# A change to a kernel

A Trainium2 kernel in raw Bass for eight cores. Each change is traced through the code before it is run; then its result is given, and at the end why.

## The inputs

From the reference program:

~~~python
kernel_name = 'mk_conv_seq_d4_conv_nchw192_r4_0d51c8'
~~~

The reference program's inputs, by name, type and shape, before any split over the cores:

~~~text
x: float32 [8, 48, 16, 16]
L0_conv_norm1_g: float32 [48]
L0_conv_norm1_b: float32 [48]
L0_conv_qkv_w: float32 [144, 48]
L0_conv_qkv_b: float32 [144]
L0_conv_proj_w: float32 [48, 48]
L0_conv_proj_b: float32 [48]
L0_conv_rpb_table: float32 [225, 6]
L0_conv_temperature: float32 [6, 1, 1]
L0_conv_norm2_g: float32 [48]
L0_conv_norm2_b: float32 [48]
L0_conv_fc1_w: float32 [192, 48]
L0_conv_fc1_b: float32 [192]
L0_conv_fc2_w: float32 [48, 192]
L0_conv_fc2_b: float32 [48]
L1_conv_gamma: float32 [48]
L1_conv_beta: float32 [48]
L1_conv_w_qkv: float32 [144, 48]
L1_conv_w_dw: float32 [144, 1, 3, 3]
L1_conv_b_dw: float32 [144]
L1_conv_w_proj: float32 [48, 48]
L1_conv_temperature: float32 [8, 1, 1]
L2_conv_x_proj_weight: float32 [4, 38, 48]
L2_conv_dt_projs_weight: float32 [4, 48, 6]
L2_conv_dt_projs_bias: float32 [4, 48]
L2_conv_A_logs: float32 [192, 16]
L2_conv_Ds: float32 [192]
L2_conv_ln_g: float32 [1, 48, 1, 1]
L2_conv_ln_b: float32 [1, 48, 1, 1]
L3_conv_norm1_g: float32 [48]
L3_conv_norm1_b: float32 [48]
L3_conv_w_sed: float32 [16, 48, 48]
L3_conv_proj_w: float32 [48, 48]
L3_conv_proj_b: float32 [48]
L3_conv_norm2_g: float32 [48]
L3_conv_norm2_b: float32 [48]
L3_conv_fc1_w: float32 [48, 192]
L3_conv_fc1_b: float32 [192]
L3_conv_fc2_w: float32 [192, 48]
L3_conv_fc2_b: float32 [48]
~~~

## The kernel

This version passes the check below. Parts that the changes do not touch are left out, as marked.

~~~python
from contextlib import ExitStack
import numpy as np
import concourse.bass as bass
import concourse.mybir as mybir
F32 = mybir.dt.float32
F32R = mybir.dt.float32r
BF16 = mybir.dt.bfloat16
I32 = mybir.dt.int32
ALU = mybir.AluOpType
ACT = mybir.ActivationFunctionType
AX = mybir.AxisListType
CORES = 8
C = 48
SIDE = 16
TOK = SIDE * SIDE
HT = TOK // 2
HB = 64
R = HB + C
ONE = C
EPS = 1e-5
WS = 8
WT = WS * WS
# ... lines 23 to 25 left out
AVW = 2 * D0 + 2
TOPK_DROP = 100.0
HID = 4 * C
HM = 64
# ... lines 30 to 33 left out
PROWS = SIDE + 2
QKV = 3 * C
TAP_PARTS = [((dy, 0), (dy, 2)) for dy in range(3)] + [((0, 1), (1, 1)), ((2, 1), None)]
TAP_AT = [(0, dy) for dy in range(3)] + [(1, 0), (1, 2)]
NTP = len(TAP_PARTS)
QPLACE = (slice(0, 3), slice(3, 6, 2), slice(4, 5))
KPLACE = (slice(2, 5), slice(0, 6, 5), slice(1, 2))
NPLACE = 6 * D1
SIDE_AT = H1 * HB
SHIFT = KPLACE[0].start * D1
NST, RDT, KDIR = 16, 6, 4
DB = 8
EB = C // DB
CB = 2
NCB = EB // CB
NCHUNK = KDIR * NCB
POS = 16
NWIN = TOK // POS
JP = POS // 2
POOL_JP = 3
DVE_JP = JP - POOL_JP
SIGNED_ORDER = (0, 5, 1, 2, 6, 3, 4, 7)
def column_map(parts):
    at, out = 0, {}
    for name, n in parts:
        out[name] = (at, n)
        at += n
    return out, at
GROUPS = {
# ... lines 63 to 74 left out
ROWS = {g: RDT + 1 if g == "step" else 128 for g in GROUPS}
MAPS = {g: column_map(parts) for g, parts in GROUPS.items()}
PLACE = {name: (g, *MAPS[g][0][name]) for g, parts in GROUPS.items() for name, _ in parts}
GAMMAS = ("a_g1", "a_g2", "b_g", "c_g", "d_g1", "d_g2")
def build(nc, drams, out):
    ctx = ExitStack()
    with ctx:
        def sb(name, shape, dt=F32):
            return ctx.enter_context(nc.sbuf_tensor(name, shape, dt))
        def sem(name):
            return ctx.enter_context(nc.semaphore(name))
# ... lines 86 to 88 left out
        def w(name, rows=slice(0, R), part=0, n=None):
            g, at, size = PLACE[name]
            n = size if n is None else n
            return tiles[g][rows, at + part * n:at + (part + 1) * n]
        ident = w("ident", all_rows)
# ... lines 94 to 174 left out
        NB = 4
# ... lines 176 to 186 left out
        bank = [ctx.enter_context(nc.psum_tensor(f"bank{i}", [128, 512], F32)) for i in range(8)]
        S = {name: sem(name) for name in (
# ... lines 189 to 194 left out
            "spread_act spread_dve v1_copied s1_mm s1_max mx_hi mx_mid less_mm less_copied s2_mm exp1 av1_mm v1_zeroed v1_ones "
            "av1_copied sums_mm rden1_set normed1 proj1_mm l1_out wd_mm wd_set z_mm xdup_mm xdup_set bc_mm bc_copied z_abs z_relu "
            "z_exp z_kept z_lost z_log z_sum ln_one_set delta_set du_set late_lost late_sum delta_late du_late dl_up dl_done dl_rep "
            "du_rep decay_set drive_set state_set weighed_set last_weighed y_mm img3_dve img3_act img3_pool signed_dve signed_pool "
            "sed_mm sed_gelu proj3_mm fc1b_mm gelu3 fc2b_mm out_set "
        ).split()}
        N = {n: sem(f"norm_{n}") for n in "cent sq var root root2 unit step scaled out".split()}
        class Norm:
            def __init__(self, number, cent, var, width=HT):
                self.at, self.cent, self.var = number + 1, bank[cent][0:R, 0:width], bank[var][0:R, 0:width]
                self.n = slice(0, width)
                self.gamma = halved[:, number:number + 1]
                self.centred = (S["y_mm"], NCHUNK) if number == 3 else (N["cent"], number + (number < 3))
        Y, DL_BANK, DU_BANK = 1, (6, 2, 3), (7, 0)
        NDL = len(DL_BANK)
        norm0, norm0b, norm1 = Norm(0, 0, 1), Norm(1, 0, 1), Norm(2, 0, 1)
        norm2, norm3, norm3b = Norm(3, Y, 0), Norm(4, 2, 3), Norm(5, 6, 7)
        def norm_variance(pe, n):
            pe.wait_ge(N["sq"], n.at)
            pe.matmul(n.var, w("avg"), sq[:, n.n], start=True, stop=True).then_inc(N["var"], 1)
        def norm_scalar(act, n, squares=True):
            if squares:
                act.wait_ge(*n.centred)
                act.activation(sq[:, n.n], n.cent, ACT.Square).then_inc(N["sq"], 1)
            act.wait_ge(N["var"], n.at)
            act.activation(root[:, n.n], n.var, ACT.Abs_reciprocal_sqrt, bias=w("eps")).then_inc(N["root"], 1)
            act.wait_ge(N["root"], n.at)
            act.activation(root2[:, n.n], root[:, n.n], ACT.Square).then_inc(N["root2"], 1)
        def norm_squares(dve, n):
            dve.wait_ge(*n.centred)
            dve.tensor_copy(cent_sb[:, n.n], n.cent).then_inc(S["cent_copied"], 1)
            dve.wait_ge(S["cent_copied"], 1)
            dve.tensor_tensor(sq[:, n.n], n.cent, cent_sb[:, n.n], ALU.mult).then_inc(N["sq"], 1)
        def norm_vector(dve, n):
            dve.wait_ge(N["root"], n.at)
            dve.tensor_tensor(unit[:, n.n], n.cent, root[:, n.n], ALU.mult).then_inc(N["unit"], 1)
            dve.wait_ge(N["root2"], n.at)
            dve.scalar_tensor_tensor(out=step[:, n.n], in0=n.var, scalar=EPS, in1=root2[:, n.n],
                                     op0=ALU.add, op1=ALU.mult).then_inc(N["step"], 1)
            dve.wait_ge(N["unit"], n.at)
            dve.wait_ge(N["step"], n.at)
            dve.scalar_tensor_tensor(out=scaled[:, n.n], in0=step[:, n.n], scalar=-3.0, in1=unit[:, n.n],
                                     op0=ALU.add, op1=ALU.mult).then_inc(N["scaled"], 1)
            dve.wait_ge(N["scaled"], n.at)
        def norm_out(dve, n, dst, beta):
            norm_vector(dve, n)
            dve.tensor_scalar(dst, scaled[:, n.n], n.gamma, w(beta), ALU.mult, ALU.add).then_inc(N["out"], 1)
        KEYS_FIRST = (1, 0)
        def own_cols(t):
            return slice(t * HT, (t + 1) * HT)
        def heads(ap):
            return ap.rearrange("p (h m) -> p h m", h=H0)
        def by_window(ap):
            return ap.rearrange("p (j r c) -> p r j c", j=2, r=WS)
        def by_row(ap):
            return ap.rearrange("p (r j c) -> p r j c", j=2, r=WS)
        def transposed(ap):
            return ap.rearrange("p (h w) -> p w h", h=SIDE)
        def tap_view(part, m):
            copy, dy = TAP_AT[part]
            at = dy * SIDE + m * HT
            return xp[tap_rows(part), copy, at:at + HT]
        def tap_rows(part):
            return slice(0, R) if TAP_PARTS[part][1] else slice(0, C)
        def place_image(half, copy, upper):
            dy, dx = ((1, 1), (1, -1)) [upper] if copy == 0 else ((1, 0), (0, 0))[upper]
            at = (half * WS + dy) * SIDE
            dst = xp[half_rows[upper], copy, at:at + HT].rearrange("p (r w) -> p r w", w=SIDE)
            src = scaled[half_rows[half], 0:HT].rearrange("p (r w) -> p r w", w=SIDE)
            return dst[:, :, max(dx, 0):SIDE + min(dx, 0)], src[:, :, max(-dx, 0):SIDE - max(dx, 0)]
        def skewed(m):
            at = m * 2 * SIDE_AT
            return wide[:, at:at + 2 * (SIDE_AT + SHIFT)].rearrange("p (s x) -> p s x", s=2)[:, :, 0:SIDE_AT] \
                .rearrange("p s (h x) -> p s h x", h=H1)[:, :, :, QPLACE[0].start * D1:QPLACE[0].stop * D1]
        def placed(m, side, place):
            at = (2 * m + side) * SIDE_AT
            return wide[:, at:at + SIDE_AT].rearrange("p (h x) -> p h x", h=H1)[:, :, 0:NPLACE].rearrange("p h (n d) -> p h n d", d=D1)[:, :, place, :]
        def pair_block(m, side, hp):
            at = (2 * m + side) * SIDE_AT + hp * 128
            return wide[:, at:at + 128]
        def q_at(h):
            return qk_st[h % 2 * HB:(h % 2 + 1) * HB, h // 2, 0, :]
        def q_less_at(h):
            return q_less[h % 2 * HB:(h % 2 + 1) * HB, h // 2, :]
        def k_at(h):
            return qk_st[h % 2 * HB:(h % 2 + 1) * HB, h // 2, 1, :]
        def by_head(ap):
            return ap.rearrange("p (s h d) -> p s h d", s=2, h=H1)
        S2_BANK = (1, 2, 3)
        AV1, LESS = 4, 0
        def v1_cells(m, ones):
            first, width, n = ((0, HB + D1, D1), (C, HB + 1, 1))[ones]
            return v1[:, m, first:first + H1 * width].rearrange("p (h x) -> p h x", x=width)[:, :, 0:n]
        def chunk(n):
            return n // NCB, n % NCB
        NSHARED = 2
        def decay_at(n):
            return bank[DL_BANK[n % NDL]]
        def reset_column(n):
            return TOK - (n // NCB >= 2)
        def weigh_states(engine, n, part=slice(0, CB)):
            return engine.tensor_tensor(weighed[:, n % NB, part, :], state[:, n % NB, part, :],
                                        rep[:, n // NCB, 1, :].unsqueeze(1).to_broadcast([128, part.stop - part.start, TOK]), ALU.mult)
        def of_parity(src, z, by_column):
            return src.rearrange("p (w h) -> p h w", w=SIDE)[:, :, z::2] if by_column else src[:, z::2]
        MIX_DVE, MIX_ACT, MIX_POOL = ((0, 0), (1, 0)), ((0, 1),), ((1, 1),)
        def place_mix(z, upper):
            dst = xn3[half_rows[upper], :, :].rearrange("p (a b z) n -> p z b a n", a=4, b=2)[:, 1 - z if upper else z]
            return dst, scaled[half_rows[z], 0:HT].rearrange("p (b a n) -> p b a n", b=2, a=4)
        def slots(jp, k3):
            j = 2 * jp
            half = (k3 ^ (j >> 3)) * (POS // 2)
            v = signed[:, jp, half:half + POS // 2, :].rearrange("p (a b z) n -> p a b (z n)", a=2, b=2)
            return v[:, ::-1 if j >> 2 & 1 else 1, ::-1 if j >> 1 & 1 else 1, :]
        def numbers(side):
            return wide[:, 0:4 * SIDE_AT].rearrange("p (m s h x) -> p m s h x", m=2, s=2, h=H1)[:, :, side, :, NPLACE:NPLACE + 2]
        FILLS = (
# ... lines 312 to 314 left out
        NZERO = len(FILLS)
        IMG_DVE = ((0, 0, 0), (1, 0, 0), (0, 0, 1), (1, 0, 1))
        IMG_ACT = ((0, 1, 0), (1, 1, 0))
        IMG_POOL = ((0, 1, 1), (1, 1, 1))
        block = ctx.enter_context(nc.Block())
        @block.sync
        def _(sync):
            for g in ("first", "qk", "window", "conv", "step", "scan", "mix"):
                sync.dma_start(tiles[g][:, :], drams[g]).then_inc(S[f"{g}_in"], 16)
            sync.wait_ge(S["out_set"], 1)
            sync.dma_start(out, o_sb[:, :]).then_inc(S["out_stored"], 16)
            sync.wait_ge(S["out_stored"], 16)
        @block.tensor
        def _(pe):
            def keep_clock(products, free):
                for _ in range(products):
                    pe.matmul(bank[free][:, :], idle[:, :], idle[:, :].unsqueeze(1).to_broadcast([128, 4, 128]), start=True, stop=True)
# ... lines 332 to 338 left out
            def shift(beta):
                return w(beta).to_broadcast([R, HT])
# ... lines 341 to 367 left out
            for biased in range(2):
# ... lines 369 to 372 left out
                for t in range(2):
                    o = bank[5 + t if not biased else (2, 4)[t]]
                    if biased:
                        pe.matmul(o[:, 0:S0W], ident, w("a_rpb", all_rows), start=True, stop=False)
# ... lines 377 to 383 left out
            pe.matmul(bank[1][0:R, R:2 * R], w("d_wpT"), w("centre"), start=True, stop=True).then_inc(S["fold_mm"], 1)
            for m in range(HB3):
                mm = pe.matmul(bank[3][:, m * R:(m + 1) * R], w("a_w2T", part=m, n=128), w("centre"), start=True, stop=True)
            mm.then_inc(S["fold_mm"], 1)
            for t in range(2):
                keep_clock((14, 2)[t], 0)
                if t:
                    pe.wait_ge(S["folded"], 3)
                pe.wait_ge(S["prob_exp"], t + 1)
                for hp in range(HP0):
                    mm = pe.transpose(bank[(7, 0)[t]][:, hp * 128:(hp + 1) * 128], prob0[:, t, hp * 128:(hp + 1) * 128], ident)
                mm.then_inc(S["prob_T"], 1)
            for t in range(2):
                keep_clock(1, 3)
                pe.wait_ge(S["prob_Tc"], t + 1)
                for u in range(2):
                    for hp in range(HP0):
                        mm = pe.matmul(bank[(1, 3)[t]][u * WT:(u + 1) * WT, hp * AVW:(hp + 1) * AVW],
                                       probT0[:, t, hp * 128 + u * WT:hp * 128 + (u + 1) * WT], vj[:, u, t, hp, :], start=True, stop=True)
                mm.then_inc(S["av_mm"], 1)
            pe.wait_ge(S["xnb_set"], 1)
            pe.matmul(norm0b.cent, w("centre"), xnb[:, :], start=True, stop=False)
            keep_clock(2, 7)
            pe.wait_ge(S["av_normed"], 2)
            pe.transpose(bank[5][0:R, 0:HT], on0[:, :], ident).then_inc(S["o_T"], 1)
            keep_clock(2, 7)
            pe.wait_ge(S["o_copied"], 1)
            pe.matmul(norm0b.cent, a_wp_c[:, :], ao0[:, :], start=False, stop=True).then_inc(N["cent"], 1)
            pe.matmul(bank[6][0:R, 0:HT], w("a_wp"), ao0[:, :], start=True, stop=True).then_inc(S["proj_mm"], 1)
            keep_clock(1, 7)
            norm_variance(pe, norm0b)
            for m in range(HB3):
                pe.matmul(bank[2][:, m * HT:(m + 1) * HT], w("a_w1", part=m, n=128), shift("a_b2"), start=m == 0, stop=False)
            keep_clock(2, 7)
            pe.wait_ge(S["a_w1_set"], 1)
            pe.wait_ge(N["scaled"], 2)
            for m in range(HB3):
                mm = pe.matmul(bank[2][:, m * HT:(m + 1) * HT], a_w1_g[:, m * 128:(m + 1) * 128], scaled[:, 0:HT], start=False, stop=m == HB3 - 1)
            mm.then_inc(S["fc1_mm"], 1)
            pe.wait_ge(S["x2b_set"], 1)
            pe.matmul(norm1.cent, w("centre"), by_window(x2b[:, :]), start=True, stop=False)
            keep_clock(2, 7)
            pe.wait_ge(S["gelu_set"], 1)
            for m in range(HB3):
                mm = pe.matmul(norm1.cent, a_w2_c[:, m * R:(m + 1) * R], by_window(hid[:, m * HT:(m + 1) * HT]), start=False, stop=m == HB3 - 1)
            mm.then_inc(N["cent"], 1)
            for m in range(HB3):
                mm = pe.matmul(bank[5][0:R, 0:HT], w("a_w2", all_rows, m, R), by_window(hid[:, m * HT:(m + 1) * HT]), start=m == 0, stop=m == HB3 - 1)
            mm.then_inc(S["fc2_mm"], 1)
            norm_variance(pe, norm1)
            keep_clock(9, 7)
            pe.wait_ge(S["wc_set"], 1)
            pe.wait_ge(S["bias_t_set"], 1)
            for m in range(2):
                pe.matmul(bank[2 + m][:, 0:QKV], one_row[:, :], bias_t[:, :], start=True, stop=False)
            keep_clock(2, 6)
            pe.wait_ge(S["img_dve"], len(IMG_DVE))
            pe.wait_ge(S["img_act"], len(IMG_ACT))
            pe.wait_ge(S["img_pool"], len(IMG_POOL))
            for m in range(2):
                for part in range(NTP):
                    mm = pe.matmul(bank[2 + m][:, 0:QKV], tap_view(part, m), wc[tap_rows(part), part, :], start=False, stop=part == NTP - 1)
                mm.then_inc(S["conv_mm"], 1)
            keep_clock(3, 0)
            pe.wait_ge(S["ident_b_set"], 1)
            for m in range(2):
                pe.wait_ge(S["k_ones"], 1)
                pe.wait_ge(S["split3"], m + 1)
                for hp in range(HP1):
                    for side in range(2):
                        at = (side * 2 + m) * 64
                        mm = pe.transpose(bank[4 + hp][:, at:at + 64].bitcast(BF16), pair_block(m, side, hp), ident_b[:, :])
                    if m:
                        mm.then_inc(S["spread_mm"], 1)
            for h in range(H1):
                if h == 0:
                    pe.wait_ge(S["spread_dve"], 1)
                elif h == 2:
                    pe.wait_ge(S["v1_copied"], 2)
                    pe.wait_ge(S["spread_act"], 1)
                elif h >= 4:
                    pe.wait_ge(S["spread_act"], max(h // 2, h - 4))
                for n in range(2):
                    mm = pe.matmul(bank[h][:, n * TOK:(n + 1) * TOK], q_at(h)[:, n * 128:(n + 1) * 128], k_at(h), start=True, stop=True)
                mm.then_inc(S["s1_mm"], 1)
            def weigh(h):
                pe.wait_ge(S["exp1"], h + 1)
                if h == 0:
                    pe.wait_ge(S["v1_ones"], 2)
                    pe.wait_ge(S["s1_max"], AV1 + 1)
                for m in range(2):
                    for n in range(2):
                        mm = pe.matmul(bank[AV1][n * HB:(n + 1) * HB, 0:HT], v1[:, m, h * HB:(h + 1) * HB], prob1[:, h % 3, m, n * HT:(n + 1) * HT],
                                       start=h == 0 and m == 0, stop=h == H1 - 1 and m == 1)
                mm.then_inc(S["av1_mm"], 1)
            def less_maximum(g):
                pe.wait_ge(S["mx_mid"], g + 1)
                if g:
                    pe.wait_ge(S["less_copied"], g)
                for m in range(2):
                    at = (2 * g + m) * 64
                    mm = pe.transpose(bank[LESS][:, at:at + 64].bitcast(BF16), pair_block(m, 0, g), ident_b[:, :])
                mm.then_inc(S["less_mm"], 1)
            for h in range(H1):
                if h % HG1 == 0:
                    g = h // HG1
                    if h == 0:
                        less_maximum(0)
                        keep_clock(2, S2_BANK[0])
                    pe.wait_ge(S["less_copied"], g + 1)
                if h < 3:
                    pe.wait_ge(S["s1_max"], S2_BANK[h] + 1)
                else:
                    pe.wait_ge(S["exp1"], h - 2)
                for m in range(2):
                    mm = pe.matmul(bank[S2_BANK[h % 3]][:, m * TOK:(m + 1) * TOK], k_at(h)[:, m * 128:(m + 1) * 128], q_less_at(h), start=True, stop=True)
                mm.then_inc(S["s2_mm"], 1)
                if h == 1:
                    less_maximum(1)
                    keep_clock(2, S2_BANK[2])
                elif h in (3, 5):
                    less_maximum(h // HG1 + 1)
                if 2 <= h < H1 - HG1:
                    weigh(h - 2)
            for h in range(H1 - HG1 - 2, H1):
                weigh(h)
            pe.wait_ge(S["s1_max"], H1)
            keep_clock(2, 6)
            pe.wait_ge(S["av1_copied"], 1)
            pe.matmul(bank[5][0:R, 0:HT], w("headrep", all_rows), av1[:, :], start=True, stop=True).then_inc(S["sums_mm"], 1)
            keep_clock(4, 6)
            pe.wait_ge(S["normed1"], 1)
            pe.matmul(bank[7][0:R, 0:HT], w("b_wp"), on1[:, :], start=True, stop=True).then_inc(S["proj1_mm"], 1)
            def step_sizes(pair):
                for half in range(2):
                    mm = pe.matmul(bank[pair][0:R, half * HT:(half + 1) * HT], wdt[:, half, pair, 0:R], xb[:, :], start=True, stop=True)
                mm.then_inc(S["z_mm"], 1)
            def replicate_bc(d):
                for which in range(2):
                    for half in range(2):
                        at = which * TOK + half * HT
                        mm = pe.matmul(bank[2 + d][:, at:at + HT], wrep[:, (2 * half + which) * KDIR + d, :, :].rearrange("p a n -> p (a n)"),
                                       xb[:, :], start=True, stop=True)
                mm.then_inc(S["bc_mm"], 1)
            keep_clock(3, 6)
            pe.wait_ge(S["l1_out"], 1)
            step_sizes(0)
            for half in range(2):
                mm = pe.matmul(bank[7][0:R, half * HT:(half + 1) * HT], w("doubler", part=half, n=R), xb[:, :], start=True, stop=True)
            mm.then_inc(S["xdup_mm"], 1)
            pe.wait_ge(S["wrep_set"], 1)
            step_sizes(1)
            for d in range(KDIR):
                replicate_bc(d)
            def replicate(n):
                d, q = chunk(n)
                for which in range(2):
                    if q == 0:
                        pe.wait_ge(S["dl_done"], 2 * d + which + 1)
                    if which:
                        if n >= 2:
                            pe.wait_ge(S["drive_set"], n - 1)
                        else:
                            pe.wait_ge(S[("xdup_set", "z_relu")[n]], 1)
                    elif n >= NDL:
                        pe.wait_ge(S["state_set"], n - NDL + 1)
                    elif n:
                        pe.wait_ge(S["bc_copied"], n)
                    to = bank[DU_BANK[n % 2]] if which else decay_at(n)
                    for i in range(CB):
                        e = q * CB + i
                        mm = pe.matmul(to[:, i * TOK:(i + 1) * TOK], selr[:, e * 128:(e + 1) * 128],
                                       (dl_hl, du_hl)[which][:, d, :], start=True, stop=True)
                    if not which:
                        at = reset_column(n)
                        mm = pe.matmul(to[:, at:at + 1], idle[:, :], idle[:, 0:1], start=True, stop=True)
                    mm.then_inc(S[("dl_rep", "du_rep")[which]], 1)
            def sum_states(n):
                d, q = chunk(n)
                pe.wait_ge(S["weighed_set"], n + 1)
                for i in range(CB):
                    if i and n >= NCHUNK - NSHARED:
                        pe.wait_ge(S["last_weighed"], n - (NCHUNK - NSHARED) + 1)
                    for z in range(2):
                        mm = pe.matmul(bank[Y][z * HB:(z + 1) * HB, 0:HT], w("selc", all_rows, q * CB + i, HB), of_parity(weighed[:, n % NB, i, :], z, d % 2),
                                       start=False, stop=n == NCHUNK - 1 and i == CB - 1)
                mm.then_inc(S["y_mm"], 1)
            pe.wait_ge(S["selr_set"], 1)
            replicate(0)
            replicate(1)
            pe.wait_ge(S["z_relu"], 2)
            pe.wait_ge(S["skip_set"], 1)
            keep_clock(2, Y)
            for z in range(2):
                for half in range(2):
                    own = slice(half * HT // 2, (half + 1) * HT // 2)
                    pe.matmul(bank[Y][z * HB:(z + 1) * HB, own], skip[:, half * HB:(half + 1) * HB], xb[:, z::2], start=half == 0, stop=False)
            for n in range(NCHUNK):
                if n + 2 < NCHUNK:
                    replicate(n + 2)
                if n >= 2:
                    sum_states(n - 2)
            sum_states(NCHUNK - 2)
            sum_states(NCHUNK - 1)
            keep_clock(1, 2)
            norm_variance(pe, norm2)
            pe.matmul(norm3.cent, w("centre"), shift("c_b"), start=True, stop=False)
            keep_clock(7, 4)
            pe.wait_ge(S["centre_set"], 1)
            pe.wait_ge(N["scaled"], 4)
            for b in range(2):
                mm = pe.matmul(bank[2][0:R, b * HT // 2:(b + 1) * HT // 2], centre_g[:, :],
                               scaled[:, 0:HT].rearrange("p (i a j b) -> p b a i j", i=4, a=4, j=4)[:, b], start=False, stop=b == 1)
            mm.then_inc(N["cent"], 1)
            keep_clock(1, 4)
            norm_variance(pe, norm3)
            keep_clock(4, 4)
            pe.wait_ge(N["out"], 2)
            for to, half_weights in ((bank[5], lambda z: ident[0:R, z * HB:(z + 1) * HB]), (bank[6], lambda z: w("centre2", part=z, n=HB))):
                for high in range(2):
                    for z in range(2):
                        for b in range(2):
                            pe.matmul(to[high * HB:(high + 1) * HB, 0:HT].rearrange("p (a b z n) -> p b z a n", a=2, b=2, z=2)[:, b, z], half_weights(z),
                                      xc[:, :].rearrange("p (i h a j b) -> p h b a i j", i=4, h=2, a=2, j=4)[:, high, b], start=z == 0 and b == 0, stop=False)
            keep_clock(4, 7)
            pe.wait_ge(S["mix_in"], 16)
            for jp in SIGNED_ORDER:
                if jp < DVE_JP:
                    pe.wait_ge(S["signed_dve"], jp + 1)
                else:
                    pe.wait_ge(S["signed_pool"], jp - DVE_JP + 1)
                for k3 in range(2):
                    mm = pe.matmul(bank[4][k3 * HB:(k3 + 1) * HB, 0:HT], w("wsed", part=jp, n=HB), slots(jp, k3), start=jp == SIGNED_ORDER[0], stop=jp == SIGNED_ORDER[-1])
            mm.then_inc(S["sed_mm"], 1)
            keep_clock(1, 2)
            pe.wait_ge(S["sed_gelu"], 1)
            pe.matmul(norm3b.cent, d_wp_c[:, :], z3[:, :], start=False, stop=True).then_inc(N["cent"], 1)
            pe.matmul(bank[5][0:R, 0:HT], w("d_wp"), z3[:, :], start=False, stop=True).then_inc(S["proj3_mm"], 1)
            keep_clock(1, 2)
            norm_variance(pe, norm3b)
            for m in range(HB3):
                pe.matmul(bank[0][:, m * HT:(m + 1) * HT], w("d_w1", part=m, n=128), shift("d_b2"), start=m == 0, stop=False)
            keep_clock(2, 2)
            pe.wait_ge(S["d_w1_set"], 1)
            pe.wait_ge(N["scaled"], 6)
            for m in range(HB3):
                mm = pe.matmul(bank[0][:, m * HT:(m + 1) * HT], d_w1_g[:, m * 128:(m + 1) * 128], scaled[:, 0:HT], start=False, stop=m == HB3 - 1)
            mm.then_inc(S["fc1b_mm"], 1)
            keep_clock(3, 2)
            pe.wait_ge(S["gelu3"], 1)
            for m in range(HB3):
                mm = pe.matmul(bank[1][0:R, 0:HT], w("d_w2", all_rows, m, R), hid3[:, m * HT:(m + 1) * HT], start=m == 0, stop=m == HB3 - 1)
            mm.then_inc(S["fc2b_mm"], 1)
        @block.scalar
        def _(act):
            act.preload_act_table(ACT.Abs_reciprocal_sqrt)
            act.wait_ge(S["first_in"], 16)
            norm_scalar(act, norm0)
            for i, t in enumerate(KEYS_FIRST):
                act.wait_ge(S["qk_mm"], i + 1)
                act.activation(qk_sq[:, own_cols(t)], bank[2 + 4 * t][0:R, 0:HT], ACT.Square).then_inc(S["qk_squared"], 1)
            for i, t in enumerate(KEYS_FIRST):
                act.wait_ge(S["len_floor"], i + 1)
                act.activation(qk_root[:, own_cols(t)], qk_len[:, own_cols(t)], ACT.Abs_reciprocal_sqrt).then_inc(S["len_root"], 1)
                act.wait_ge(S["len_root"], i + 1)
                act.activation(qk_root2[:, own_cols(t)], qk_root[:, own_cols(t)], ACT.Square).then_inc(S["len_root2"], 1)
            act.wait_ge(S["tmask_set"], 1)
            act.wait_ge(S["qk_normed"], 1)
            for h in (4, 5):
                a = act.activation(kx[:, h, :], qk_n[:, HT:TOK], ACT.Copy, scale=tmask[:, h:h + 1])
            a.then_inc(S["kx_odd"], 1)
            act.wait_ge(S["v_mm"], 1)
            act.wait_ge(S["zeroed"], 3)
            act.activation(vj[:, :, :, :, :].rearrange("p u t h d -> p (u t h) d")[:, :, 0:2 * D0],
                           bank[4][:, 0:4 * C].rearrange("p (g d) -> p g d", d=2 * D0), ACT.Copy).then_inc(S["v_copied"], 1)
            act.preload_act_table_set("natural_log_exp_and_others")
            act.wait_ge(S["wd_mm"], 1)
            act.activation(wdt[:, :, :, :].rearrange("p a b n -> p (a b n)"), bank[0][0:R, :], ACT.Copy).then_inc(S["wd_set"], 1)
            act.wait_ge(S["window_in"], 16)
            act.activation(ident_b[:, :], ident, ACT.Copy).then_inc(S["ident_b_set"], 1)
            act.wait_ge(S["scan_in"], 16)
            act.activation(a_col[:, :], w("c_alog", all_rows), ACT.Exp).then_inc(S["a_exp"], 1)
            act.wait_ge(S["zeroed"], NZERO)
            act.activation(ln_one[:, :], on1[0:R, 0:1], ACT.Ln, bias=1.0).then_inc(S["ln_one_set"], 1)
            act.wait_ge(S["fold_mm"], 1)
            act.activation(a_wp_c[:, :], bank[1][0:R, 0:R], ACT.Copy).then_inc(S["folded"], 1)
            act.activation(d_wp_c[:, :], bank[1][0:R, R:2 * R], ACT.Copy).then_inc(S["folded"], 1)
            act.wait_ge(S["fold_mm"], 2)
            act.activation(a_w2_c[:, :], bank[3][:, 0:HB3 * R], ACT.Copy).then_inc(S["folded"], 1)
            for t in range(2):
                act.wait_ge(S["row_max"], t + 1)
                if t == 0:
                    for h in range(H0):
                        a = act.activation(prob0[:, t, h * WT:(h + 1) * WT], logit[:, t, h, :], ACT.Exp, bias=nmx0[:, t, h:h + 1])
                    a.then_inc(S["prob_exp"], 1)
                else:
                    act.wait_ge(S["logit_less"], 1)
                    act.activation(prob0[:, t, :], logit[:, t, :, :].rearrange("p h m -> p (h m)"), ACT.Exp).then_inc(S["prob_exp"], 1)
            for t in range(2):
                act.wait_ge(S["prob_T"], t + 1)
                act.activation(probT0[:, t, :], bank[(7, 0)[t]][:, 0:S0W], ACT.Copy).then_inc(S["prob_Tc"], 1)
            act.preload_act_table(ACT.Abs_reciprocal_sqrt)
            act.wait_ge(S["o_T"], 1)
            act.activation(ao0[:, :], bank[5][0:R, 0:HT], ACT.Copy).then_inc(S["o_copied"], 1)
            norm_scalar(act, norm0b)
            act.preload_act_table(ACT.Gelu)
            act.wait_ge(S["fc1_mm"], 1)
            act.activation(hid[:, :], bank[2][:, 0:HB3 * HT], ACT.Gelu).then_inc(S["gelu_set"], 1)
            act.preload_act_table(ACT.Abs_reciprocal_sqrt)
            norm_scalar(act, norm1)
            act.wait_ge(S["conv_in"], 16)
            act.wait_ge(N["scaled"], 3)
            for half, copy, upper in IMG_ACT:
                dst, src = place_image(half, copy, upper)
                act.activation(dst, src, ACT.Identity, scale=halved[half_rows[half], 2:3], bias=w("b_b", half_rows[half])).then_inc(S["img_act"], 1)
            act.preload_act_table_set("natural_log_exp_and_others")
            for m in range(2):
                act.wait_ge(S["conv_mm"], m + 1)
                act.activation(skewed(m).rearrange("p s h (n d) -> p s h n d", d=D1),
                               by_head(bank[2 + m][:, 0:2 * C]).unsqueeze(3).to_broadcast([128, 2, H1, 3, D1]), ACT.Copy).then_inc(S["split1"], 1)
                act.wait_ge(S["res1"], m + 1)
                act.activation(placed(m, 0, QPLACE[1]), by_head(cres[:, m, :])[:, 0].unsqueeze(2).to_broadcast([128, H1, 2, D1]), ACT.Copy).then_inc(S["split2_q"], 1)
            act.wait_ge(S["v1_zeroed"], 1)
            for m in range(2):
                act.activation(v1_cells(m, 0), bank[2 + m][:, 2 * C:QKV].rearrange("p (h d) -> p h d", d=D1), ACT.Copy).then_inc(S["v1_copied"], 1)
            for hp in range(1, HP1):
                act.wait_ge(S["spread_mm"], hp + 1)
                act.activation(qk_st[:, hp, :, :].rearrange("p s n -> p (s n)"), bank[4 + hp][:, 0:TOK].bitcast(BF16), ACT.Copy).then_inc(S["spread_act"], 1)
            def copy_less(g):
                act.wait_ge(S["less_mm"], g + 1)
                act.activation(q_less[:, g, :], bank[LESS][:, g * 128:(g + 1) * 128].bitcast(BF16), ACT.Copy).then_inc(S["less_copied"], 1)
            copy_less(0)
            for h in range(H1):
                act.wait_ge(S["s2_mm"], h + 1)
                if h >= 3:
                    act.wait_ge(S["av1_mm"], h - 2)
                act.activation(prob1[:, h % 3, :, :].rearrange("p m n -> p (m n)"), bank[S2_BANK[h % 3]][:, :], ACT.Exp).then_inc(S["exp1"], 1)
                if h in (0, 2, 4):
                    copy_less(h // 2 + 1)
            act.wait_ge(S["av1_mm"], H1)
            act.activation(av1[:, :], bank[AV1][:, 0:HT], ACT.Copy).then_inc(S["av1_copied"], 1)
            def soft_exp(p):
                act.wait_ge(S["z_mm"], p + 1)
                act.activation(zabs[:, p, :], bank[p][0:R, 0:TOK], ACT.Abs).then_inc(S["z_abs"], 1)
                act.wait_ge(S["z_abs"], p + 1)
                act.activation(zexp[:, p, :], zabs[:, p, :], ACT.Exp, scale=-1.0).then_inc(S["z_exp"], 1)
            def soft_log(p):
                act.wait_ge(S["z_exp"], p + 1)
                act.activation(zlog[:, p, :], zexp[:, p, :], ACT.Ln, bias=1.0).then_inc(S["z_log"], 1)
            def copy_bc(d):
                act.wait_ge(S["bc_mm"], d + 1)
                src, dst = bank[2 + d][:, :], rep[:, d, :, :].rearrange("p a n -> p (a n)")
                if d % 2:
                    src = src.rearrange("p (a h w) -> p a w h", a=2, h=SIDE)
                    dst = dst.rearrange("p (a w h) -> p a w h", a=2, h=SIDE)
                act.activation(dst, src, ACT.Copy).then_inc(S["bc_copied"], 1)
            def upper_bits(d):
                for which in range(2):
                    act.wait_ge(S[("delta_set", "du_set")[which] if d < 2 else ("delta_late", "du_late")[which]], 1)
                    rows = half_rows[d % 2]
                    src, dst = (delta, du)[which][rows, d // 2, :], (dl_hl, du_hl)[which][rows, d, :]
                    if d % 2:
                        src, dst = transposed(src), dst.rearrange("p (w h) -> p w h", w=SIDE)
                    act.activation(dst, src, ACT.Copy).then_inc(S["dl_up"], 1)
            def decays(n):
                d, q = chunk(n)
                act.wait_ge(S["dl_rep"], n + 1)
                at = reset_column(n)
                for i, part in enumerate((slice(0, at), slice(at + 1, CB * TOK))):
                    e = d * EB + q * CB + i
                    a = act.activation(decay_at(n)[:, part], decay_at(n)[:, part], ACT.Exp, scale=a_col[:, e:e + 1])
                a.then_inc(S["decay_set"], 1)
            soft_exp(0)
            act.wait_ge(S["xdup_mm"], 1)
            act.activation(x_dup[:, :], bank[7][0:R, 0:TOK], ACT.Copy).then_inc(S["xdup_set"], 1)
            soft_log(0)
            soft_exp(1)
            copy_bc(0)
            soft_log(1)
            upper_bits(0)
            upper_bits(1)
            act.wait_ge(S["a_neg"], 1)
            for n in range(NCHUNK):
                decays(n)
                if n < KDIR - 1:
                    copy_bc(n + 1)
                if n in (3, 4):
                    upper_bits(n - 1)
            act.preload_act_table(ACT.Abs_reciprocal_sqrt)
            norm_scalar(act, norm2)
            norm_scalar(act, norm3)
            act.wait_ge(S["mix_in"], 16)
            act.wait_ge(N["scaled"], 5)
            act.wait_ge(S["zeroed"], NZERO)
            for z, upper in MIX_ACT:
                dst, src = place_mix(z, upper)
                act.activation(dst, src, ACT.Identity, scale=halved[half_rows[z], 4:5], bias=w("d_b1", half_rows[z])).then_inc(S["img3_act"], 1)
            act.preload_act_table(ACT.Gelu)
            act.wait_ge(S["sed_mm"], 1)
            act.activation(z3[:, :], bank[4][0:R, 0:HT], ACT.Gelu).then_inc(S["sed_gelu"], 1)
            act.preload_act_table(ACT.Abs_reciprocal_sqrt)
# ... lines 785 to 789 left out
        def _(dve):
# ... lines 791 to 833 left out
            def next_largest(t, first, last):
                dve.wait_ge(S["top_cut"], t + 1)
                for h in range(first, last):
                    op = dve.max(top_b[:, t, h, :], dropped[:, t, h, :])
                if last == H0:
                    op.then_inc(S["top_b8"], 1)
            def among_largest(t):
                dve.wait_ge(S["top_b8"], t + 1)
                dve.tensor_tensor(keep[:, t, :, :], sc[t], top_b[:, t, :, 7:8].to_broadcast([128, H0, WT]), ALU.is_ge).then_inc(S["keep_set"], 1)
            def put_kept(t):
                dve.wait_ge(S["keep_set"], t + 1)
                dve.wait_ge(S["dropped_set"], t + 1)
                dve.wait_ge(S["biased_mm"], t + 1)
                dve.copy_predicated(logit[:, t, :, :], keep[:, t, :, :].bitcast(I32), heads(bank[(2, 4)[t]][:, 0:S0W])).then_inc(S["logit_set"], 1)
            def row_maxima(t):
                dve.wait_ge(S["logit_set"], t + 1)
                dve.tensor_reduce(nmx0[:, t, :], logit[:, t, :, :], AX.X, ALU.max, negate=True).then_inc(S["row_max"], 1)
# ... lines 851 to 926 left out
            def soft_max(p):
                dve.wait_ge(S["z_abs"], p + 1)
                dve.tensor_scalar(zrelu[:, p, :], bank[p][0:R, 0:TOK], 0.0, ln_one[:, 0:1], ALU.max, ALU.subtract).then_inc(S["z_relu"], 1)
            def soft_kept(p):
                dve.wait_ge(S["z_exp"], p + 1)
                dve.tensor_scalar(kept1[:, p, :], zexp[:, p, :], 1.0, -1.0, ALU.add, ALU.add).then_inc(S["z_kept"], 1)
# ... lines 933 to 948 left out
            def lower_bits(d):
                for which in range(2):
                    dve.wait_ge(S["dl_up"], 2 * d + which + 1)
                    rows, other = half_rows[d % 2], half_rows[1 - d % 2]
                    src, split = (delta, du)[which][rows, d // 2, :], (dl_hl, du_hl)[which]
                    up, low = split[rows, d, :].bitcast(F32), split[other, d, :]
                    if d % 2:
                        src = transposed(src)
                        up, low = (ap.rearrange("p (w h) -> p w h", w=SIDE) for ap in (up, low))
                    dve.tensor_tensor(low, src, up, ALU.subtract).then_inc(S["dl_done"], 1)
            def drive_in(n):
                d, q = chunk(n)
                if q == 0:
                    dve.wait_ge(S["bc_copied"], d + 1)
                dve.wait_ge(S["du_rep"], n + 1)
                if n >= NB:
                    dve.wait_ge(S["state_set"], n - NB + 1)
                dve.tensor_tensor(drive[:, n % NB, :, :], bank[DU_BANK[n % 2]][:, :].rearrange("p (i n) -> p i n", i=CB),
                                  rep[:, d, 0, :].unsqueeze(1).to_broadcast([128, CB, TOK]), ALU.mult).then_inc(S["drive_set"], 1)
            def scan(n):
                d, q = chunk(n)
                way = -1 if d >= 2 else 1
                dve.wait_ge(S["decay_set"], n + 1)
                dve.wait_ge(S["drive_set"], n + 1)
                if n >= NB:
                    dve.wait_ge(S["weighed_set"], n - NB + 1)
                flat = [t[:, n % NB, :, :].rearrange("p i n -> p (i n)")[:, ::way] for t in (state, drive)]
                dve.tensor_tensor_scan(flat[0], decay_at(n)[:, 0:CB * TOK][:, ::way], flat[1], 0.0, ALU.mult, ALU.add).then_inc(S["state_set"], 1)
# ... lines 977 to 1013 left out
        def _(pool):
# ... lines 1015 to 1062 left out
            for n in range(NCHUNK):
                pool.wait_ge(S["state_set"], n + 1)
                if n % NCB == 0:
                    pool.wait_ge(S["bc_copied"], n // NCB + 1)
                if n >= NB:
                    pool.wait_ge(S["y_mm"], n - NB + 1)
                weigh_states(pool, n, slice(0, CB if n < NCHUNK - NSHARED else 1)).then_inc(S["weighed_set"], 1)
            pool.wait_ge(S["weighed_set"], NCHUNK)
            pool.wait_ge(S["mix_in"], 16)
# ... lines 1072 to 1084 left out
    def conj(v):
        if len(v) == 1:
            return v
        h = len(v) // 2
        return np.concatenate([conj(v[:h]), -v[h:]])
    def mult(a, b):
        if len(a) == 1:
            return a * b
        h = len(a) // 2
        a1, a2, b1, b2 = a[:h], a[h:], b[:h], b[h:]
        return np.concatenate([mult(a1, b1) - mult(conj(b2), a2), mult(b2, a1) + mult(a2, conj(b1))])
# ... lines 1096 to 1099 left out
    def put(name):
        g, at, n = PLACE[name]
        return arrays[g][:, at:at + n]
    def column(name, value, n=1):
        for half in range(2):
            put(name)[half * HB:half * HB + C] = np.reshape(value, (C, n))
    def matrix(name, value):
        for half in range(2):
            lo = half * HB
            put(name)[lo:lo + C, lo:lo + C] = value
    def mlp(tag, w1, b1, w2, b2):
        for m in range(HB3):
            units = slice(m * HM, (m + 1) * HM)
            for half in range(2):
                lo = half * HB
                here = slice(m * 128 + half * HM, m * 128 + (half + 1) * HM)
                put(f"{tag}_w1")[lo:lo + C, here] = w1[:, units]
                put(f"{tag}_w1")[ONE, here] = b1[units]
                put(f"{tag}_w2")[half * HM:(half + 1) * HM, m * R + lo:m * R + lo + C] = w2[units]
        column(f"{tag}_c2", b2)
# ... lines 1120 to 1211 left out
def kernel(**inputs):
# ... lines 1213 to 1217 left out
    drams = {g: nc.dram_tensor(f"w_{g}", u.shape, F32, kind="ExternalInput").ap() for g, u in shared.items()}
    out = nc.dram_tensor("out", (R, HT), F32, kind="ExternalOutput").ap()
# ... lines 1220 to 1222 left out
    for i in range(CORES):
        first = shared["first"].copy()
        x = v["x"][i].reshape(C, 2, WS, 2, WS).transpose(1, 0, 3, 2, 4).reshape(2, C, HT)
        for half in range(2):
            first[half * HB:half * HB + C, at:at + n] = x[half]
        in_maps.append({f"w_{g}": first if g == "first" else u for g, u in shared.items()})
    results = run_bass_kernel_spmd(nc, in_maps, core_ids=list(range(CORES))).results
    halves = np.stack([r["out"] for r in results])
# ... lines 1231 to 1233 left out
~~~

## The check

Each version is built for the chip and then run in the instruction-level simulator with its race detector on. The run must end, and the outputs must be finite and agree with the reference within bounds. A version can fail by a data race, a semaphore race, a deadlock, NaN or inf, wrong values, a read of memory that it has not written, or a refusal by the build. The simulator fills memory that was never written with NaN and refuses most reads of bytes that still belong to an earlier tile. The race detector takes semaphore waits and drains, with what follows from them, as order. Queue order serves between TensorE's matmuls and transposes, except in the row-tile case below; on another engine it does not order a compute instruction's write after an earlier compute instruction's read, whatever the distance. It also counts as data races, when nothing orders them, two engines on one PSUM bank and 32-partition quadrant, reads included; two matmuls from different row tiles of one tiling mode into one bank and quadrant; and two Pool instructions in which different Q7 cores both read or both write the same 16 partitions, the cores being counted from each operand's start partition. A wait on an engine's compute instruction covers its earlier compute instructions. Most reads of SBUF or PSUM bytes last written under another tensor's name are refused, padding included.

## Change 1, to the kernel above

~~~diff
--- before.py
+++ after.py
@@ -581,6 +581,7 @@
             for n in range(NCHUNK):
                 if n + 2 < NCHUNK:
                     replicate(n + 2)
+                    keep_clock(4 if n < 3 else 1, 4)
                 if n >= 2:
                     sum_states(n - 2)
             sum_states(NCHUNK - 2)
~~~

### Trace

1. One hunk, in the tensor block's chunk loop. After each `replicate(n + 2)` it adds `keep_clock(4 if n < 3 else 1, 4)`. That means 4 matmuls for n = 0, 1, 2 and 1 matmul for n = 3..9, each into `bank[4][:, :]` with operands from `idle`. No semaphore, tensor or shape is added.

2. Constants for the loop: C = 48, DB = 8, EB = 6, CB = 2, NCB = 3, KDIR = 4, NCHUNK = 12. So `n + 2 < NCHUNK` holds for n = 0..9. `DL_BANK = (6, 2, 3)`, `DU_BANK = (7, 0)` and `Y = 1`, so neither the replications nor the sums use bank 4.

3. Legality of the added matmul. `keep_clock` issues `pe.matmul(bank[free][:, :], idle[:, :], idle[:, :].unsqueeze(1).to_broadcast([128, 4, 128]), start=True, stop=True)`. The output is 128 × 512 fp32, one whole bank, in all four quadrants. The same call with other banks runs earlier in the tensor block, so `idle` is set and its shapes fit. The form is legal; what remains is who owns bank 4.

4. Users of bank 4 near this point. `AV1 = 4` is read by `act.activation(av1[:, :], bank[AV1][:, 0:HT], ACT.Copy).then_inc(S["av1_copied"], 1)`, and the tensor queue has `pe.wait_ge(S["av1_copied"], 1)` well before the loop. That user closes.

5. A second user: `replicate_bc(d)` writes `bank[2 + d][:, at:at + HT]` for `d in range(KDIR)`, that is banks 2, 3, 4 and 5. For d = 2 the replicated B and C rows of direction 2 sit in all 512 columns of bank 4. Only ScalarE's `copy_bc(2)` takes them out, with `src, dst = bank[2 + d][:, :], rep[:, d, :, :]...`. Is that copy over before the first added matmul?

6. Place of `copy_bc(2)` on the scalar queue. `copy_bc(0)` comes before the loop. Then `for n in range(NCHUNK): decays(n)` with `if n < KDIR - 1: copy_bc(n + 1)`. The order is decays(0), copy_bc(1), decays(1), copy_bc(2), decays(2), copy_bc(3). Completion of `copy_bc(2)` is bc_copied = 3; the first later signal that covers it is decay_set = 3.

7. Trip n = 0 on the tensor queue. `replicate(2)` has chunk (0, 2), so there is no `dl_done` wait. For which = 0, n = 2 is below NDL = 3, so the wait is `pe.wait_ge(S["bc_copied"], n)`, value 2: copies 0 and 1 only. For which = 1 the wait is drive_set >= 1; `drive_in(0)` itself needs bc_copied >= 1 and du_rep >= 1. Neither reaches 3. Four matmuls then write bank 4 with nothing that waits on `copy_bc(2)`.

8. Could an earlier wait cover it? Before the loop come `selr_set`, `z_relu` >= 2, `skip_set`, and the waits of replicate(0) and replicate(1): dl_done 1 and 2, xdup_set, bc_copied 1, z_relu 1. The ScalarE events named by these waits all precede decays(0). None can stand behind `copy_bc(2)`, which also needs decays(1) ahead of it on its own queue.

9. Trip n = 1: `replicate(3)`, chunk (1, 0), waits dl_done 3 and 4, state_set >= 1 and drive_set >= 2. `scan(0)` needs decay_set 1, which precedes copy_bc(2). Trip n = 2: `replicate(4)` waits state_set >= 2, hence decay_set 2, still ahead of copy_bc(2), and drive_set >= 3, where `drive_in(2)` is still in direction 0. Both trips remain unordered.

10. Trip n = 3: `replicate(5)` waits state_set >= 3, and `scan(2)` waits decay_set 3, issued after `copy_bc(2)` on the strict-FIFO scalar queue. From here to n = 9 the printed copy is covered. The bare later trips close; the first three do not.

11. Consequence. A TensorE write and a ScalarE read share bank 4, same bytes and all quadrants, with no order. The Trainium skill's PSUM page makes any two engines on one bank and quadrant at once a collision, and says semaphores must guard it. In addition `start=True` overwrites the B/C values, so a late copy would put the idle product into `rep[:, 2]` and spoil direction 2.

12. Ranking: the unordered pair at n = 0 exists on every schedule and is what a detector of waits sees; wrong values depend on which side wins, and are second. No semaphore count changes and no wait is added, so there is no deadlock. Forecast: a data race between the added bank 4 matmuls and `copy_bc(2)`.

Verdict before the run: it fails with a data race (chance of passing: 3 in 100).

### Result

The version failed with a data race.

~~~text
PsumBankConflict: PSUM bank conflict (core 0): PE WRITE(bank4) and the earlier Activation READ(bank4) both use PSUM bank 4, partitions 0-31, and nothing orders them: the earlier instruction is Activation instruction #78 and engine PE is only synchronized with Activation instructions through #75.
Prior Instruction I-849 : ACT Activation wait:S[bc_mm]>=3 out=[dt.float32@rep_set+1024:[[2048, 128], [1, 512]]] in=[dt.float32@bank4_set:[[512, 128], [1, 512]], 0, 1, 0] func=ActivationFunctionType.Copy  update:S[bc_copied]++1
Current Instruction I-444 :  PE Matmult out=[dt.float32@bank4_set:[[512, 128], [1, 512]]] in=[dt.bfloat16@idle_set:[[128, 128], [0, 4], [1, 128]], dt.bfloat16@idle_set:[[128, 128], [1, 128]]] start_tensor_calc=True stop_tensor_calc=True tile_size=(128, 128) tile_position=(0, 0) 
~~~

## Trying a fix

Step 7 found it. Activation instruction #78 is `copy_bc(2)` (`bc_mm` >= 3, reading `bank4`). PE, issuing the added `keep_clock` matmul, is synchronized only through #75. Banks 0-3 and 5-7 are used nearby too, so bank 4 stays and needs a wait for `bc_copied` 3.

~~~diff
--- before.py
+++ after.py
@@ -582,4 +582,6 @@
                 if n + 2 < NCHUNK:
                     replicate(n + 2)
+                    if n == 0:
+                        pe.wait_ge(S["bc_copied"], KDIR - 1)
                     keep_clock(4 if n < 3 else 1, 4)
                 if n >= 2:
~~~

The third `bc_copied` increment comes from `copy_bc(2)`, so every added write follows its read. The new risk is deadlock: that copy stands behind `decays(1)`, which needs `dl_rep` 2 from `replicate(1)`, issued before the loop, so no cycle forms. The fourth increment comes later on the same engine and cannot disturb the wait. Later printed bank 4 uses are all on TensorE or behind `sed_mm`. A reader in left-out lines is a small remaining risk. Chance of passing: 94 in 100.

The patched version passed the check.

The run confirms that the wait for `bc_copied` 3 removes the reported race without a deadlock; the patched version was not run on a chip. It cures the fault and keeps every added matmul. It gives up an overlap: the first fillers and `replicate(3)` can no longer run before `copy_bc(2)` ends. Starting the fillers at n = 3 would need no wait by the printed lines, but would drop the first twelve.

## Why change 1 failed

The rule is the check's: two engines on one PSUM bank and quadrant, reads included, need an order. Before the change, the first PE write to bank 4 after `replicate_bc(2)` was `keep_clock(7, 4)`. It follows `sum_states(NCHUNK - 1)`, whose `weighed_set` wait leads back through `state_set` and `decay_set` past `copy_bc(2)`. At n = 0 the tensor queue has waited only for `bc_copied` 2, which is `copy_bc(1)`, instruction #75 of the message; #76 and #77 are the two activations of `decays(1)`, and #78 is the copy.

On a chip. A chip could be harmed (not run): the PSUM page describes collision errors and wrong reads, and a matmul ahead of the copy would overwrite the data.

The trace in hindsight. The real cause was reached; steps 5 to 7 decided it and hold.

Steps 8 and 9 lean on the vector engine's issue order, which is partly left out. The result settles that nothing hidden orders the reported pair; it does not separately show trips n = 1 and n = 2. In the reported order the copy's read was the earlier one, so the spoiled direction of step 11 was not seen. The patched version's wait also removes that second risk.

To carry over. When filler matmuls are added to a PSUM bank that looks idle, find the last access, read or write, that another engine makes to a quadrant of that bank which the filler writes. Check that the waits taken on the tensor queue, with what follows from them, cover its completion at the first trip, not only at later ones. The next access by another engine must in turn be ordered after the fillers.
